# A change to a kernel

A Trainium2 kernel in raw Bass. Each change is traced through the code before it is run; then its result is given, and at the end why.

## The inputs

From the reference program:

~~~python
kernel_name = 'mk_gnn_preln_d2_gnn_r8_38e143'
~~~

The reference program's inputs, by name, type and shape:

~~~text
x: float32 [6250, 256]
src: int32 [100000]
dst: int32 [100000]
edge_attr_64: float32 [100000, 64]
edge_type_8: int32 [100000]
L0_gnn_G: float32 [256, 64]
L0_gnn_Wi: float32 [256, 256]
L0_gnn_bi: float32 [256]
L0_gnn_Wj: float32 [256, 256]
L0_gnn_bj: float32 [256]
L0_gnn_res_w1: float32 [3, 256, 256]
L0_gnn_res_b1: float32 [3, 256]
L0_gnn_res_w2: float32 [3, 256, 256]
L0_gnn_res_b2: float32 [3, 256]
L0_gnn_Wv: float32 [256, 256]
L0_gnn_bv: float32 [256]
L1_gnn_W_rel: float32 [3, 8, 256, 256]
L1_gnn_W_root: float32 [3, 256, 256]
L1_gnn_bias: float32 [3, 256]
~~~

## The kernel

This version passes the check below. Parts that the changes do not touch are left out, as marked.

~~~python
from contextlib import ExitStack
import concourse.bass as bass
from concourse import mybir
P = 128
N, E, D, RBF, REL, LAYERS, RES = 6250, 100000, 256, 64, 8, 3, 3
NT = -(-N // P)
NPAD = NT * P
TAILROWS = N - (NT - 1) * P
COLS = E // P // 4 * 4
REST = E - COLS * P
# ... lines 11 to 16 stand in the diff
BODY = 32
BODIES = NCH // BODY
SC, SW = 7 * P, 8 * P
SEGS = [28] + [n for k in range(8, 18) for n in (k - 7, 7)]
TOP = 1 << 30
BIG = 0x7F7FFFFF
DUMMY = TOP | 62 << 24
ADDR = 13_600
LN2 = 0.6931471805599453
EPS = 1e-5
def wait(eng, sem, value):
    if not isinstance(value, int):
        eng.wait_ge(sem, value)
        if eng.engine in (mybir.EngineType.Activation, mybir.EngineType.DVE, mybir.EngineType.Pool):
            eng.nop(nofuse=True)
    elif value > 0:
        eng.wait_ge(sem, value)
# ... lines 34 to 107 left out
class Program:
    def __init__(self, nc, ctx, a):
# ... lines 110 to 112 left out
        def sb(name, shape, dt=f32):
            return ctx.enter_context(nc.sbuf_tensor(name, shape, dt))
        self.xj_table = nc.dram_tensor("xj_table", [NPAD, D], f32, kind="Internal").ap()
        self.edges = nc.dram_tensor("edges", [E + P, FW], f32, kind="Internal").ap()
        self.xr = [nc.dram_tensor(f"xr{i}", [NPAD * REL, D], f32, kind="Internal").ap() for i in range(2)]
        self.X = sb("X", [P, NT * D])
        self.V = sb("V", [P, (NT + 1) * D])
        self.WT = sb("WT", [P, 9 * 512])
        self.R0 = sb("R0", [P, 2 * REL * D])
        self.GT = sb("GT", [P, D])
        self.bias9 = sb("bias9", [P, D])
        self.bcol = sb("bcol", [P, LAYERS * 2])
        self.b1, self.b1neg, self.b2 = (sb(n, [P, 2 * RES]) for n in ("b1", "b1neg", "b2"))
        self.roots = sb("roots", [P, LAYERS * 512])
        self.rows = sb("rows", [P, NCH], i32)
        self.node = sb("node", [P, NCH])
        self.flag_s, self.flag_d = sb("flag_s", [1, HALVES], i32), sb("flag_d", [1, HALVES], i32)
        self.iota = sb("iota", [P, P])
        self.ident = sb("ident", [P, P])
        self.ones = sb("ones", [P, P])
        self.lane = sb("lane", [P, 1])
        self.sign = sb("sign", [P, 1])
        self.epsc = sb("epsc", [P, 1])
        self.cnt = sb("cnt", [P, NT])
        self.padi = sb("padi", [P, NT], i32)
        self.padf = sb("padf", [P, NT])
        self.padm = sb("padm", [P, NT], u8)
        self.padkey = [sb(f"padkey{i}", [P, NT], i32) for i in range(2)]
        self.arena = sb("arena", [P, ADDR])
        self.at = 0
        K = [self.part(SW) for _ in range(4)]
        self.K0, self.K1, self.Z, self.E = K
        self.dkey = self.part(KC).bitcast(i32)
        self.shared = self.at
        self.bank = [ctx.enter_context(nc.psum_tensor(f"bank{i}", [P, 512], f32)) for i in range(4)]
        self.upper = ctx.enter_context(nc.psum_tensor("upper", [P, 2048], f32))
        self.bank += [self.upper[:, k * 512:(k + 1) * 512] for k in range(4)]
        self.wide = self.upper[:, 1024:2048]
        self.s_in = [self.sem(f"gathered{k}") for k in range(8)]
    def part(self, n):
        self.at += n
        assert self.at <= ADDR, self.at
        return self.arena[:, self.at - n:self.at]
    def sem(self, name):
        return self.ctx.enter_context(self.nc.semaphore(name))
    def count_step(self, dve, g, key, eq, counted):
        ALU = mybir.AluOpType
        wait(dve, counted, g - 1)
        self.nc.vector.tensor_scalar(eq[g % 2], key, self.iota[:, g:g + 1], 0.0, ALU.is_equal, ALU.add,
                                     accum_out=self.cnt[:, g:g + 1]).then_inc(counted, 1)
    def pads(self, dve, totals, ready, steps, keys):
        nc, ALU = self.nc, mybir.AluOpType
        dve.wait_ge(ready, 1)
        nc.vector.tensor_scalar(self.padi[:, :], totals, float(P - 1), None, ALU.add).then_inc(steps, 1)
# ... lines 167 to 179 left out
    def tile_flags(self, dve, flag, steps, base):
# ... lines 181 to 189 left out
        nc.vector.scalar_tensor_tensor(ne, t_f[:, 0:NCH], 1.0, ne, ALU.add, ALU.mult).then_inc(steps, 1)
# ... lines 191 to 193 left out
        for k in range(2):
            nc.vector.scalar_tensor_tensor(two[:, k, :], four[:, :, 2 * k + 1], 64.0, four[:, :, 2 * k], ALU.mult,
                                           ALU.add).then_inc(steps, 1)
        wait(dve, steps, base + 6)
        nc.vector.scalar_tensor_tensor(flag[:, :], two[:, 1, :], 4096.0, two[:, 0, :], ALU.mult, ALU.add).then_inc(steps, 1)
        wait(dve, steps, base + 7)
    def join_stats(self, dve, stats, mean, var, tmp, sem, base):
# ... lines 201 to 203 left out
        nc.vector.tensor_tensor(mean, s6[:, :, 1], s6[:, :, 4], ALU.add).then_inc(sem, 1)
# ... lines 205 to 207 left out
        nc.vector.tensor_tensor(var, s6[:, :, 2], s6[:, :, 5], ALU.add).then_inc(sem, 1)
        wait(dve, sem, base + 5)
        nc.vector.tensor_tensor(var, var, tmp, ALU.add).then_inc(sem, 1)
# ... lines 211 to 213 left out
    def prepare(self):
        nc, a, f32, i32 = self.nc, self.a, self.f32, self.i32
        ALU, ACT = mybir.AluOpType, mybir.ActivationFunctionType
        ds, bank = bass.ds, self.bank
        X, V, WT, R0, bias9 = self.X, self.V, self.WT, self.R0, self.bias9
        sem = self.sem
        s_pad, s_c = sem("p_pad"), sem("p_consts")
        s_x, s_ix, s_w, s_b = sem("p_x"), sem("p_indices"), sem("p_weights"), sem("p_biases")
# ... lines 222 to 225 left out
        s_h, s_e, s_l = sem("p_h"), sem("p_exp"), sem("p_log")
        s_xs, s_tr, s_xst, s_mm, s_out = (sem("p_xs"), sem("p_xs_transposed"), sem("p_xst"), sem("p_projected"),
                                          sem("p_outputs"))
        s_ab, s_e2, s_l2 = sem("p_abs"), sem("p_exp2"), sem("p_log2")
        s_xjo = sem("p_xj_rows")
        s_wr = [sem(f"p_xj_written{i}") for i in range(3)]
        s_fl = [sem(f"p_f_loaded{i}") for i in range(2)]
        s_ts = [sem(f"p_edges_written{i}") for i in range(2)]
        s_rp, s_zr, s_sg = sem("p_repacked"), sem("p_zero_rows"), sem("p_sign")
        self.at = self.shared
        self.eid, self.loc = self.part(NCH).bitcast(i32), self.part(NCH)
        src, typ = self.rows[:, 0:KC], self.node[:, 0:KC].bitcast(i32)
        dst = self.roots[:, 0:KC].bitcast(i32)
        fs = [self.part(PIECE * RBF) for _ in range(2)]
        ts = [self.part(PIECE * FW) for _ in range(2)]
        stats = self.part(6 * NT)
        mean, var, rstd, nmr, t0, t1 = (self.part(NT) for _ in range(6))
        eq = [V[:, 5120 + k * KC:5120 + k * KC + KC // 4].bitcast(self.u8) for k in range(2)]
        zt = self.part(FW)
        key, tmp, eidc = self.E[:, 0:KC], self.Z[:, 0:KC].bitcast(i32), self.K1[:, 0:KC].bitcast(i32)
        skey = self.K0[:, 0:KC].bitcast(i32)
        sort = Sort(self, "s")
        at = [0]
        def part(n):
            at[0] += n
            return R0[:, at[0] - n:at[0]]
        hb, eb, xsb, xst, lb = ([part(n) for _ in range(2)] for n in (D, D, D, D, 2 * D))
        xjo = [part(D) for _ in range(3)]
        squares = ([("L0_gnn_Wi", None), ("L0_gnn_Wj", None)] + [("L0_gnn_res_w1", k) for k in range(RES)]
                   + [("L0_gnn_res_w2", k) for k in range(RES)] + [("L0_gnn_Wv", None)])
        raw = [V[:, m * 512:(m + 1) * 512] for m in range(9)]
        rawg = V[:, 9 * 512:9 * 512 + D]
        slots = [(seg, k, min(q, n - k)) for seg, n in enumerate(SEGS) for q in [4 if seg else 7] for k in range(0, n, q)]
        slots += [(len(SEGS), 0, 0)]
        assert len(slots) <= NT
        with nc.Block() as block:
            @block.gpsimd
            def _(eng):
# ... lines 264 to 266 left out
                nc.gpsimd.memset(typ[:, COLS:KC], 0).then_inc(s_pad, 1)
                nc.gpsimd.memset(X[:, (NT - 1) * D:NT * D], 0.0).then_inc(s_pad, 1)
                nc.gpsimd.memset(bias9[:, :], 0.0).then_inc(s_pad, 1)
                nc.gpsimd.iota(eidc[:, 0:COLS], pattern=[[1, COLS]], base=TOP, channel_multiplier=COLS).then_inc(s_c, 1)
                nc.gpsimd.iota(eidc[:, COLS:COLS + 2], pattern=[[P, 2]], base=TOP + COLS * P, channel_multiplier=1).then_inc(s_c, 1)
                nc.gpsimd.iota(eidc[:, COLS + 2:KC], pattern=[[0, 2]], base=TOP + E, channel_multiplier=1).then_inc(s_c, 1)
                nc.gpsimd.iota(self.iota[:, :], pattern=[[1, P]], base=0, channel_multiplier=0, **big).then_inc(s_c, 1)
                nc.gpsimd.iota(self.lane[:, :], pattern=[[0, 1]], base=0, channel_multiplier=1, **big).then_inc(s_c, 1)
                for buf in (self.K0, self.K1, self.Z, self.E):
                    nc.gpsimd.iota(buf[:, SC:SW].bitcast(i32), pattern=[[0, P]], base=BIG, channel_multiplier=0).then_inc(s_c, 1)
                nc.gpsimd.iota(self.K0[:, KC:SC].bitcast(i32), pattern=[[0, SC - KC]], base=DUMMY + E,
                               channel_multiplier=1).then_inc(s_c, 1)
                nc.gpsimd.iota(self.padkey[0][:, :], pattern=[[0, NT]], base=TOP + (127 << 17) + E,
                               channel_multiplier=1).then_inc(s_c, 1)
                nc.gpsimd.iota(self.padkey[1][:, :], pattern=[[0, NT]], base=TOP + (255 << 16),
                               channel_multiplier=0).then_inc(s_c, 1)
                nc.gpsimd.iota(self.padi[:, :], pattern=[[1, NT]], base=0, channel_multiplier=0).then_inc(s_c, 1)
                nc.gpsimd.memset(self.ident[:, :], 0.0).then_inc(s_c, 1)
                nc.gpsimd.memset(self.ones[:, :], 1.0).then_inc(s_c, 1)
                nc.gpsimd.memset(self.epsc[:, :], EPS).then_inc(s_c, 1)
                nc.gpsimd.memset(V[:, NT * D:(NT + 1) * D], 0.0).then_inc(s_c, 1)
                nc.gpsimd.memset(zt, 0.0).then_inc(s_c, 1)
                for p in range(2):
                    nc.gpsimd.memset(ts[p], 0.0).then_inc(s_c, 1)
# ... lines 291 to 298 stand in the diff
                    n = PIECE if k < NPIECE else 2
# ... lines 300 to 305 stand in the diff
                    return a[name][0:COLS * P].rearrange("(p c) -> p c", c=COLS)
                sp.wait_ge(s_pad, 5)
                for name, to in (("src", src), ("dst", dst), ("edge_type_8", typ)):
                    sp.dma_start(to[:, 0:COLS], indices(name)).then_inc(s_ix, 16)
                    for c in range(2):
                        n = P if c == 0 else REST - P
                        first = COLS * P + c * P
                        sp.dma_start(to[0:n, COLS + c:COLS + c + 1],
                                     a[name][first:first + n].rearrange("(p c) -> p c", c=1)).then_inc(s_ix, 16)
                sp.dma_start(X[:, 0:(NT - 1) * D].rearrange("p (t d) -> p t d", d=D),
                             a["x"][0:(NT - 1) * P, :].rearrange("(t p) d -> p t d", p=P)).then_inc(s_x, 16)
                sp.dma_start(X[0:TAILROWS, (NT - 1) * D:NT * D], a["x"][(NT - 1) * P:N, :]).then_inc(s_x, 16)
                frows = a["edge_attr_64"][0:COLS * P, :].rearrange("(p c) r -> p (c r)", c=COLS)
                trows = self.edges[0:COLS * P, :].rearrange("(p c) w -> p (c w)", c=COLS)
                def load(k):
                    if k < NPIECE:
                        sp.dma_start(fs[k % 2], frows[:, k * PIECE * RBF:(k + 1) * PIECE * RBF]).then_inc(s_fl[k % 2], 16)
                    else:
                        for c in range(2):
                            n = P if c == 0 else REST - P
                            first = COLS * P + c * P
                            sp.dma_start(fs[k % 2][0:n, c * RBF:(c + 1) * RBF],
                                         a["edge_attr_64"][first:first + n, :]).then_inc(s_fl[k % 2], 16)
                load(0)
                load(1)
                for k in range(NPIECE + 1):
                    sp.wait_ge(s_rp, 2 * k + 2)
                    if k + 2 <= NPIECE:
                        load(k + 2)
                    if k < NPIECE:
                        sp.dma_start(trows[:, k * PIECE * FW:(k + 1) * PIECE * FW], ts[k % 2]).then_inc(s_ts[k % 2], 16)
                    else:
                        for c in range(2):
                            n = P if c == 0 else REST - P
                            first = COLS * P + c * P
                            sp.dma_start(self.edges[first:first + n, :], ts[k % 2][0:n, c * FW:(c + 1) * FW]).then_inc(s_ts[k % 2], 16)
                sp.wait_ge(s_c, 21)
                sp.dma_start(self.edges[E:E + P, :], zt).then_inc(s_zr, 16)
                sp.wait_ge(s_zr, 16)
                for p in range(2):
                    n = len(range(p, NPIECE + 1, 2))
                    sp.wait_ge(s_ts[p], 16 * (n + (1 if NPIECE % 2 == p else 0)))
            @block.scalar
            def _(act):
                for m, (name, k) in enumerate(squares):
                    w = a[name] if k is None else a[name][k, :, :]
                    act.dma_start(raw[m].rearrange("p (h k) -> p h k", h=2), w.rearrange("(h p) k -> p h k", p=P)).then_inc(s_w, 16)
                g4 = rawg.rearrange("p (h c r) -> p h c r", h=2, c=2)
                for c in range(2):
                    act.dma_start(g4[:, :, c, :], a["L0_gnn_G"].rearrange("(h p) r -> p h r", p=P)).then_inc(s_w, 16)
                wait(act, s_pad, 5)
                rows = [("L0_gnn_bi", 0), ("L0_gnn_bj", 1), ("L0_gnn_bv", 8)]
                for name, b in rows:
                    act.dma_start(bias9[b:b + 1, :], a[name].rearrange("(o d) -> o d", o=1)).then_inc(s_b, 16)
                for l in range(LAYERS):
                    for h in range(2):
                        act.dma_start(self.bcol[:, 2 * l + h:2 * l + h + 1],
                                      a["L1_gnn_bias"][l, h * P:(h + 1) * P].rearrange("(p o) -> p o", o=1)).then_inc(s_b, 16)
                for r in range(RES):
                    for h in range(2):
                        for to, name in ((self.b1, "L0_gnn_res_b1"), (self.b2, "L0_gnn_res_b2")):
                            act.dma_start(to[:, 2 * r + h:2 * r + h + 1],
                                          a[name][r, h * P:(h + 1) * P].rearrange("(p o) -> p o", o=1)).then_inc(s_b, 16)
                nc.scalar.preload_act_table_set("natural_log_exp_and_others")
                for m in range(9):
                    wait(act, s_wt, m + 1)
                    nc.scalar.activation(WT[:, m * 512:(m + 1) * 512], bank[m % 4][:, :], ACT.Copy).then_inc(s_wc, 1)
                wait(act, s_wt, 10)
                nc.scalar.activation(self.GT[:, :], bank[1][:, 0:D], ACT.Copy).then_inc(s_wc, 1)
                wait(act, s_agg, 7)
                wait(act, s_c, 21)
                nc.scalar.activation(t0, var, ACT.Ln, bias=self.epsc[:, 0:1]).then_inc(s_ln, 1)
                wait(act, s_ln, 1)
                nc.scalar.activation(rstd, t0, ACT.Exp, scale=-0.5).then_inc(s_exp, 1)
                wait(act, s_nw, 5)
                wait(act, s_wc, 10)
                def front(t):
                    p = t % 2
                    wait(act, s_xs, t - 1)
                    nc.scalar.activation(hb[p], X[:, t * D:(t + 1) * D], ACT.Relu, bias=nmr[:, t:t + 1],
                                         scale=rstd[:, t:t + 1]).then_inc(s_h, 1)
                    wait(act, s_h, t + 1)
                    nc.scalar.activation(eb[p], hb[p], ACT.Exp, scale=-1.0).then_inc(s_e, 1)
                    wait(act, s_e, t + 1)
                    nc.scalar.activation(eb[p], eb[p], ACT.Ln, bias=1.0).then_inc(s_l, 1)
                def turned(t):
                    wait(act, s_tr, t + 1)
                    wait(act, s_mm, t - 1)
                    nc.scalar.activation(xst[t % 2], bank[t % 2][:, 0:D], ACT.Copy).then_inc(s_xst, 1)
                def back(t):
                    p = t % 2
                    wait(act, s_mm, t + 1)
                    wait(act, s_out, t - 1)
                    nc.scalar.activation(lb[p], bank[2 + p][:, :], ACT.Abs).then_inc(s_ab, 1)
                    wait(act, s_ab, t + 1)
                    nc.scalar.activation(lb[p], lb[p], ACT.Exp, scale=-1.0).then_inc(s_e2, 1)
                    wait(act, s_e2, t + 1)
                    nc.scalar.activation(lb[p], lb[p], ACT.Ln, bias=1.0).then_inc(s_l2, 1)
                def write(t):
                    wait(act, s_xjo, t + 1)
                    act.dma_start(self.xj_table[t * P:(t + 1) * P, :], xjo[t % 3]).then_inc(s_wr[t % 3], 16)
                front(0)
                for t in range(NT + 2):
                    if t + 1 < NT:
                        front(t + 1)
                    if t < NT:
                        turned(t)
                    if 1 <= t <= NT:
                        back(t - 1)
                    if t >= 3:
                        write(t - 3)
                write(NT - 1)
                for k in range(3):
                    wait(act, s_wr[k], 16 * len(range(k, NT, 3)))
            @block.tensor
            def _(pe):
                pe.wait_ge(s_w, 16 * 11)
                pe.wait_ge(s_c, 21)
                for m in range(9):
                    wait(pe, s_wc, m - 3)
                    for kh in range(2):
                        for nh in range(2):
                            last = nc.tensor.transpose(bank[m % 4][:, kh * D + nh * P:kh * D + nh * P + P],
                                                       raw[m][:, nh * D + kh * P:nh * D + kh * P + P], self.ident[:, :])
                    last.then_inc(s_wt, 1)
                pe.wait_ge(s_wc, 6)
                for nh in range(2):
                    last = nc.tensor.transpose(bank[1][:, nh * P:(nh + 1) * P], rawg[:, nh * P:(nh + 1) * P], self.ident[:, :])
                last.then_inc(s_wt, 1)
                pe.wait_ge(s_cnt, NT)
                nc.tensor.matmul(self.bank[5][:, 0:NT], self.ones[:, :], self.cnt[:, :], start=True, stop=True).then_inc(s_tot, 1)
                pe.wait_ge(s_wc, 10)
                pe.wait_ge(s_b, 16 * 21)
                def front(t, p):
                    pe.wait_ge(s_xs, t + 1)
                    wait(pe, s_xst, t - 1)
                    for h in range(2):
                        last = nc.tensor.transpose(bank[p][:, h * P:(h + 1) * P], xsb[p][:, h * P:(h + 1) * P], self.ident[:, :])
                    last.then_inc(s_tr, 1)
                def back(t, p):
                    pe.wait_ge(s_xst, t + 1)
                    wait(pe, s_out, t - 1)
                    out = bank[2 + p]
                    for mh in range(2):
                        o = out[:, mh * P:(mh + 1) * P]
                        nc.tensor.matmul(o, bias9[:, mh * P:(mh + 1) * P], self.ident[:, 0:1].to_broadcast([P, P]),
                                         start=(mh == 0), stop=False, skip_group_check=True)
                        for k in range(2):
                            nc.tensor.matmul(o, WT[:, k * D + mh * P:k * D + mh * P + P], xst[p][:, k * P:(k + 1) * P],
                                             start=False, stop=True, skip_group_check=True)
                    o = out[:, D:2 * D]
                    nc.tensor.matmul(o, self.ident[:, 1:2].to_broadcast([P, P]), bias9[:, :], start=False, stop=False,
                                     skip_group_check=True)
                    for k in range(2):
                        last = nc.tensor.matmul(o, xst[p][:, k * P:(k + 1) * P], WT[:, 512 + k * D:512 + (k + 1) * D],
                                                start=False, stop=True, skip_group_check=True)
                    last.then_inc(s_mm, 1)
                for t in range(NT + 1):
                    if t < NT:
                        front(t, t % 2)
                    if t:
                        back(t - 1, (t - 1) % 2)
                    if t + 1 < len(slots) and slots[t + 1][1] == 0:
                        sort.switch(pe, slots[t + 1][0])
            @block.vector
            def _(dve):
                wait(dve, s_ix, 16 * 9)
                wait(dve, s_c, 21)
                wait(dve, s_pad, 5)
                nc.vector.tensor_scalar(tmp, src, 7, None, ALU.logical_shift_right).then_inc(s_ip, 1)
                nc.vector.tensor_copy(self.wide[:, SC:SW], self.K0[:, SC:SW]).then_inc(s_ip, 1)
                for k in range(2):
                    keys = self.padkey[k][:, :]
                    nc.vector.scalar_tensor_tensor(keys, self.padi[:, :], 24, keys, ALU.logical_shift_left,
                                                   ALU.bitwise_or).then_inc(s_sg, 1)
                wait(dve, s_sg, 2)
                nc.vector.tensor_copy(self.padi[:, 0:1], self.lane[:, :]).then_inc(s_sg, 1)
                wait(dve, s_sg, 3)
                nc.vector.tensor_scalar(self.padi[:, 1:2], self.padi[:, 0:1], 1, None, ALU.bitwise_and).then_inc(s_sg, 1)
                wait(dve, s_sg, 4)
                nc.vector.tensor_scalar(self.sign[:, :], self.padi[:, 1:2], 2.0, -1.0, ALU.mult, ALU.add).then_inc(s_sg, 1)
                wait(dve, s_sg, 5)
                nc.vector.scalar_tensor_tensor(skey, src, 17, eidc, ALU.logical_shift_left, ALU.bitwise_or).then_inc(s_ip, 1)
                wait(dve, s_ip, 3)
                nc.vector.tensor_copy(key, tmp).then_inc(s_ip, 1)
                wait(dve, s_ip, 4)
                for g in range(NT):
                    self.count_step(dve, g, key, eq, s_cnt)
                nc.vector.tensor_scalar(tmp, dst, P - 1, None, ALU.bitwise_and).then_inc(s_ip, 1)
                nc.vector.scalar_tensor_tensor(eidc, src, float(REL), typ, ALU.mult, ALU.add).then_inc(s_ip, 1)
# ... lines 496 to 500 left out
                wait(dve, s_ip, 9)
                nc.vector.tensor_scalar(self.dkey, tmp, TOP, None, ALU.bitwise_or).then_inc(s_ip, 1)
                wait(dve, s_ip, 10)
                wait(dve, s_x, 32)
                for t in range(NT):
                    nc.vector.bn_stats(stats[:, 6 * t:6 * t + 6], X[:, t * D:(t + 1) * D]).then_inc(s_st, 1)
                wait(dve, s_st, NT)
                self.join_stats(dve, stats, mean, var, t0, s_agg, 0)
                self.pads(dve, self.bank[5][:, 0:NT], s_tot, s_pads, self.padkey[0][:, :])
                wait(dve, s_exp, 1)
                nc.vector.tensor_tensor(t1, rstd, rstd, ALU.mult).then_inc(s_nw, 1)
                wait(dve, s_nw, 1)
                nc.vector.scalar_tensor_tensor(t1, var, EPS, t1, ALU.add, ALU.mult).then_inc(s_nw, 1)
                wait(dve, s_nw, 2)
                nc.vector.tensor_scalar(t1, t1, -0.5, 1.5, ALU.mult, ALU.add).then_inc(s_nw, 1)
                wait(dve, s_nw, 3)
                nc.vector.tensor_tensor(rstd, rstd, t1, ALU.mult).then_inc(s_nw, 1)
# ... lines 518 to 547 stand in the diff
                wait(dve, s_flag, 2)
                nc.vector.tensor_copy(self.loc, self.K1[:, 0:NCH].bitcast(i32)).then_inc(s_flag, 1)
                wait(dve, s_flag, 3)
                self.tile_flags(dve, self.flag_s, s_flag, 3)
    def tile_end(self, pe, flag, q, s_pair, s_tile, s_taken, seed, use=None):
        with pe.If(flag > 0):
            pe.wait_ge(s_pair, q + 1)
            pe.sem_inc(s_tile, 1)
            if use:
                with pe.If(flag > 1):
                    use(flag)
            pe.wait_ge(s_taken, flag)
            seed(flag)
    def flags(self, pe, table, q):
        word = pe.value_load(table[0:1, bass.ds(q, 1)], min_val=0, max_val=(1 << 24) - 1)
        return [((word >> (6 * k)) & 63).with_bounds(min_val=0, max_val=NT) for k in range(4)]
    def interactions(self):
        nc, f32, i32 = self.nc, self.f32, self.i32
        ALU, ACT = mybir.AluOpType, mybir.ActivationFunctionType
        ds, bank, sem = bass.ds, self.bank, self.sem
        V = self.V
        self.at = self.shared + 2 * NCH
        FR = [self.part(4 * FW) for _ in range(8)]
        xj = [self.R0[:, k * 4 * D:(k + 1) * 4 * D] for k in range(4)]
        msg = [self.part(2 * D) for _ in range(4)]
        hot = [self.part(4 * P) for _ in range(4)]
# ... lines 574 to 579 left out
        s_tr, s_ft, s_mm, s_msg, s_hot = sem("m_f_transposed"), sem("m_ft"), sem("m_filters"), sem("m_msg"), sem("m_hot")
        s_agg, s_tile, s_taken = sem("m_agg"), sem("m_tile"), sem("m_taken")
        s_cnt, s_tot, s_pads, s_list = sem("m_counted"), sem("m_totals"), sem("m_pads"), sem("m_list")
        with nc.Block() as block:
            @block.gpsimd
            def _(eng):
                nc.gpsimd.iota(self.K0[:, KC:SC].bitcast(i32), pattern=[[0, SC - KC]], base=DUMMY + E,
                               channel_multiplier=1).then_inc(s_init, 1)
                def filters(g):
                    for k in range(8):
                        H, j = 2 * g + k // 4, k % 4
                        if j == 0:
                            wait(eng, s_tr, H - 8 + 1)
                            wait(eng, s_msg, 2 * (H - 8) + 2)
                        eng.indirect_dma_start(out=FR[H % 8][:, j * FW:(j + 1) * FW], out_offset=None, in_=self.edges,
                                               in_offset=bass.IndirectOffsetOnAxis(ap=self.eid[:, 4 * H + j:4 * H + j + 1], axis=0)).then_inc(s_fr[H % 8], 16)
                def atoms(g):
                    for k in range(8):
                        H, j = 2 * g + k // 4, k % 4
                        if j == 0:
                            wait(eng, s_fr[H % 8], 64 * (H // 8 + 1))
                            wait(eng, s_msg, 2 * (H - 4) + 2)
                        eng.indirect_dma_start(out=xj[H % 4][:, j * D:(j + 1) * D], out_offset=None, in_=self.xj_table,
# ... lines 603 to 610 left out
            def _(pe):
                def seed(t):
                    nc.tensor.matmul(bank[0][:, 0:D], self.ident[:, :], V[:, ds(t * D, D)], start=True, stop=True,
                                     skip_group_check=True)
                def transposes(i, h):
# ... lines 616 to 622 left out
                    last.then_inc(s_tr, 1)
# ... lines 624 to 667 left out
            def _(act):
                with act.Fori(0, NT) as t:
                    wait(act, s_tile, t + 1)
                    nc.scalar.activation(V[:, ds(t * D, D)], bank[0][:, 0:D], ACT.Copy).then_inc(s_taken, 1)
            @block.vector
            def _(dve):
                iota = self.iota[:, :].unsqueeze(1).to_broadcast([P, 4, P])
                at_seg = [0, 0]
                def evacuate(H):
                    wait(dve, s_tr, H + 1)
# ... lines 678 to 726 left out
    def finish(self):
        nc, f32, i32 = self.nc, self.f32, self.i32
        ALU, ACT = mybir.AluOpType, mybir.ActivationFunctionType
        ds, bank, sem = bass.ds, self.bank, self.sem
        X, V, WT, R0, bias9 = self.X, self.V, self.WT, self.R0, self.bias9
        self.at = 0
        part = self.part
        t1, H = part(1024), part(1024)
        xts = part(1024)
        xro = [part(REL * D) for _ in range(2)]
        rst = part(48)
# ... lines 738 to 745 left out
        s_wr = [sem(f"f_rel_written{i}") for i in range(2)]
# ... lines 747 to 749 left out
        with nc.Block() as block:
            @block.sync
            def _(sp):
                for k in range(2):
                    sp.dma_start(R0[:, k * REL * D:(k + 1) * REL * D].rearrange("p (r d) -> p r d", d=D),
                                 self.a["L1_gnn_W_rel"][0, :, k * P:(k + 1) * P, :].rearrange("r p d -> p r d")).then_inc(s_rel0, 16)
                for k in range(LAYERS):
                    sp.dma_start(self.roots[:, k * 512:(k + 1) * 512].rearrange("p (h d) -> p h d", h=2),
                                 self.a["L1_gnn_W_root"][k, :, :].rearrange("(h p) d -> p h d", p=P)).then_inc(s_rel0, 16)
                def write(b):
                    for j in range(tiles(b)):
                        t = 4 * b + j
                        sp.wait_ge(s_ea, 2 * (t + 1))
                        sp.wait_ge(s_ev, 2 * (t + 1))
                        sp.dma_start(xr2[ds(t * P, P), :], xro[j % 2]).then_inc(s_wr[j % 2], 16)
                with sp.Fori(0, NBLK - 1) as b:
                    write(b)
                write(NBLK - 1)
                sp.wait_ge(s_wr[0], 16 * (NT - NT // 2))
                sp.wait_ge(s_wr[1], 16 * (NT // 2))
            @block.tensor
            def _(pe):
# ... lines 772 to 792 left out
                def chain(b, before):
                    nb = tiles(b)
                    vb = V[:, ds(4 * b * D, nb * D)].rearrange("p (t k n) -> p k t n", k=2, n=P)
# ... lines 796 to 846 left out
            def _(act):
                nc.scalar.preload_act_table_set("natural_log_exp_and_others")
                def evac(b, j):
                    t = 4 * b + j
                    if not isinstance(t, int) or t >= 2:
                        wait(act, s_wr[j % 2], 16 * (2 * b + j // 2))
# ... lines 853 to 855 left out
                def chain(b, before):
                    nb = tiles(b)
                    n = nb * P
                    for r in range(RES):
# ... lines 860 to 863 left out
                        for mh in range(2):
                            nc.scalar.activation(t1[:, mh * 512:mh * 512 + n], bank[mh][:, 0:n], ACT.Abs,
                                                 bias=self.b1[:, 2 * r + mh:2 * r + mh + 1]).then_inc(s_abs, 1)
                        both = t1.rearrange("p (k n) -> p k n", k=2)[:, :, 0:n]
                        wait(act, s_abs, 7 * b + 2 * r + 2)
                        nc.scalar.activation(both, both, ACT.Exp, scale=-1.0).then_inc(s_exp, 1)
                        wait(act, s_exp, 4 * b + r + 1)
                        nc.scalar.activation(both, both, ACT.Ln, bias=1.0).then_inc(s_log, 1)
# ... lines 872 to 875 left out
                    vb = V[:, ds(4 * b * D, nb * D)].rearrange("p (t k n) -> p k t n", k=2, n=P)
# ... lines 877 to 879 left out
                    nc.scalar.activation(both, both, ACT.Exp, scale=-1.0).then_inc(s_exp, 1)
                    wait(act, s_exp, 4 * b + 4)
                    nc.scalar.activation(both, both, ACT.Ln, bias=1.0).then_inc(s_log, 1)
# ... lines 883 to 885 left out
                    nc.scalar.activation(rst[:, 0:nb], rst[:, 12:12 + nb],
                                         ACT.Ln, bias=self.epsc[:, 0:1]).then_inc(s_lv, 1)
                    wait(act, s_lv, b + 1)
                    nc.scalar.activation(rst[:, 0:nb], rst[:, 0:nb], ACT.Exp, scale=-0.5).then_inc(s_r0, 1)
                    wait(act, s_nw, 5 * b + 5)
                    wait(act, s_h, 4 * b + 4)
                    for j in range(nb):
                        nc.scalar.activation(t1[:, j * D:(j + 1) * D], X[:, ds((4 * b + j) * D, D)], ACT.Relu,
                                             bias=rst[:, 4 + j:5 + j], scale=rst[:, j:j + 1]).then_inc(s_h2, 1)
                    for j in range(nb):
                        t = 4 * b + j
                        wait(act, s_xt, t + 1)
                        nc.scalar.activation(V[:, ds(t * D, D)], xts[:, j * D:(j + 1) * D], ACT.Copy).then_inc(s_vt, 1)
# ... lines 899 to 906 left out
            def _(dve):
                def evac(b, j):
                    t = 4 * b + j
                    if not isinstance(t, int) or t >= 2:
                        wait(dve, s_wr[j % 2], 16 * (2 * b + j // 2))
# ... lines 912 to 914 left out
                def chain(b, before):
                    nb = tiles(b)
                    n = nb * P
                    vb = V[:, ds(4 * b * D, nb * D)].rearrange("p (t k n) -> p k t n", k=2, n=P)
                    for r in range(RES):
# ... lines 920 to 924 left out
                        for mh in range(2):
                            last = nc.vector.scalar_tensor_tensor(H[:, mh * 512:mh * 512 + n], bank[mh][:, 0:n],
                                                                  self.b1neg[:, 2 * r + mh:2 * r + mh + 1],
                                                                  t1[:, mh * 512:mh * 512 + n], ALU.max, ALU.add)
# ... lines 929 to 932 left out
                        for mh in range(2):
                            last = nc.vector.scalar_tensor_tensor(vb[:, mh, :, :],
                                                                  bank[mh][:, 0:n].rearrange("p (t n) -> p t n", n=P),
                                                                  self.b2[:, 2 * r + mh:2 * r + mh + 1], vb[:, mh, :, :],
                                                                  ALU.add, ALU.add)
# ... lines 938 to 940 left out
                    for mh in range(2):
                        last = nc.vector.scalar_tensor_tensor(H[:, mh * 512:mh * 512 + n].rearrange("p (t n) -> p t n", n=P),
                                                              vb[:, mh, :, :], 0.0,
                                                              t1[:, mh * 512:mh * 512 + n].rearrange("p (t n) -> p t n", n=P),
                                                              ALU.max, ALU.add)
# ... lines 946 to 948 left out
                    for j in range(nb):
# ... lines 950 to 952 left out
                        nc.vector.tensor_tensor(xt, xt, bank[2 + j % 2][:, 0:D], ALU.add).then_inc(s_x, 1)
# ... lines 954 to 962 left out
                    nc.vector.scalar_tensor_tensor(w_, rst[:, 12:12 + nb], EPS, w_, ALU.add, ALU.mult).then_inc(s_nw, 1)
                    wait(dve, s_nw, 5 * b + 2)
                    nc.vector.tensor_scalar(w_, w_, -0.5, 1.5, ALU.mult, ALU.add).then_inc(s_nw, 1)
# ... lines 966 to 978 left out
                nc.vector.tensor_tensor(self.b2[:, :], self.b2[:, :], bank[7][:, 0:2 * RES], ALU.add).then_inc(s_c1, 1)
# ... lines 980 to 987 left out
    def relational_layer(self, l):
        nc, a, f32, i32 = self.nc, self.a, self.f32, self.i32
        ALU, ACT = mybir.AluOpType, mybir.ActivationFunctionType
        ds, bank, sem = bass.ds, self.bank, self.sem
        X, V = self.X, self.V
        last_layer = l == LAYERS - 1
        self.at = 0
        ring = [self.part(4 * D) for _ in range(8)]
        hot = [self.WT[:, k * 4 * P:(k + 1) * 4 * P] for k in range(8)]
        xro = [self.part(REL * D) for _ in range(2)]
        xts = self.part(D)
# ... lines 999 to 1002 left out
        nm = f"r{l}_"
# ... lines 1004 to 1010 left out
        def block_of(b):
            n = min(4, NT - 4 * b)
            return n * P, V[:, 4 * b * D:(4 * b + n) * D].rearrange("p (t k n) -> p k t n", k=2, n=P)
        def keep(eng, copy, mh):
            for b in range(NBLK):
                n, vb = block_of(b)
                wait(eng, s_rp, b + 1)
                copy(vb[:, mh, :, :], bank[1 + b % 2 * 3 + mh][:, 0:n].rearrange("p (t n) -> p t n", n=P)).then_inc(s_re[mh], 1)
        if last_layer:
            s_kept, s_res, s_out = sem(nm + "kept"), sem(nm + "residual"), sem(nm + "out")
        else:
            s_w, s_ea = sem(nm + "weights"), sem(nm + "rel_out")
            s_wr = [sem(f"{nm}written{i}") for i in range(2)]
        with nc.Block() as block:
            @block.sync
            def _(sp):
                if not last_layer:
                    for k in range(2):
                        sp.dma_start(rel[:, k * REL * D:(k + 1) * REL * D].rearrange("p (r d) -> p r d", d=D),
                                     a["L1_gnn_W_rel"][l + 1, :, k * P:(k + 1) * P, :].rearrange("r p d -> p r d")).then_inc(s_w, 16)
                    def write(t, p):
                        sp.wait_ge(s_ea, 4 * t + 15)
                        sp.dma_start(nxt[ds(t * P, P), :], xro[p]).then_inc(s_wr[p], 16)
                    with sp.Fori(0, NT // 2) as i:
# ... lines 1035 to 1037 left out
                    sp.wait_ge(s_wr[0], 16 * (NT - NT // 2))
                    sp.wait_ge(s_wr[1], 16 * (NT // 2))
                    sp.wait_ge(s_w, 32)
                else:
                    G = 7
                    with sp.Fori(0, NT // G - 1) as i:
                        sp.wait_ge(s_res, i + 1)
                        sp.dma_start(a["out"][ds(i * G * P, G * P), :].rearrange("(t p) d -> p t d", p=P),
                                     X[:, ds(i * G * D, G * D)].rearrange("p (t d) -> p t d", d=D)).then_inc(s_out, 16)
                    sp.wait_ge(s_res, NT // G)
                    sp.dma_start(a["out"][(NT - G) * P:(NT - 1) * P, :].rearrange("(t p) d -> p t d", p=P),
                                 X[:, (NT - G) * D:(NT - 1) * D].rearrange("p (t d) -> p t d", d=D)).then_inc(s_out, 16)
                    sp.dma_start(a["out"][(NT - 1) * P:N, :], X[0:TAILROWS, (NT - 1) * D:NT * D]).then_inc(s_out, 16)
                    sp.wait_ge(s_out, 16 * (NT // G + 1))
            @block.gpsimd
            def _(eng):
                for c in range(NCH):
                    H, j = divmod(c, 4)
                    if j == 0:
                        wait(eng, s_agg, 4 * (H - 8) + 4)
                    eng.indirect_dma_start(out=ring[H % 8][:, j * D:(j + 1) * D], out_offset=None, in_=table,
                                           in_offset=bass.IndirectOffsetOnAxis(ap=self.rows[:, c:c + 1], axis=0)).then_inc(s_in[H % 8], 16)
            @block.vector
            def _(dve):
# ... lines 1062 to 1068 left out
                if last_layer:
                    G = 7
                    wait(dve, s_kept, NT + 2)
                    with dve.Fori(0, NT // G) as i:
                        xg = X[:, ds(i * G * D, G * D)]
                        nc.vector.tensor_tensor(xg, xg, V[:, ds(i * G * D, G * D)], ALU.add).then_inc(s_res, 1)
            @block.scalar
            def _(act):
                def take(t):
                    wait(act, s_tile, t + 1)
                    for mh in range(2):
                        last = nc.scalar.activation(V[:, ds(t * D + mh * P, P)], bank[0][:, mh * P:(mh + 1) * P], ACT.Relu,
                                                    bias=self.bcol[:, 2 * l + mh:2 * l + mh + 1])
                    last.then_inc(s_taken, 1)
                def out(t, p):
                    if last_layer:
                        wait(act, s_mr, t + 1)
                        wait(act, s_xt, t + 2)
                        nc.scalar.activation(V[:, ds(t * D, D)], bank[1][:, 0:D], ACT.Copy).then_inc(s_kept, 1)
                        return
                    for c in range(4):
                        wait(act, s_mr, 4 * t + c + 1)
                        if c == 0:
                            if not isinstance(t, int):
                                wait(act, s_wr[p], 8 * (t - p))
                            elif t >= 2:
                                wait(act, s_wr[p], 16 * (t // 2))
                        nc.scalar.activation(xro[p][:, c * 512:(c + 1) * 512], bank[4 + c][:, :], ACT.Copy).then_inc(s_ea, 1)
                def hand(t):
                    wait(act, s_taken, t + 1)
                    nc.scalar.activation(xts, V[:, ds(t * D, D)], ACT.Copy).then_inc(s_xt, 1)
# ... lines 1100 to 1117 left out
            def _(pe):
                def seed(t):
                    nc.tensor.matmul(bank[0][:, 0:D], self.ident[:, :], V[:, ds(t * D, D)], start=True, stop=True,
# ... lines 1121 to 1166 left out
    def skewed(self, eng, front, back):
        front(0, 0)
        front(1, 1)
        back(0, 0)
        front(2, 0)
        back(1, 1)
        with eng.Fori(1, NT // 2) as i:
            front(2 * i + 1, 1)
            back(2 * i, 0)
            front(2 * i + 2, 0)
            back(2 * i + 1, 1)
        back(NT - 1, 0)
# ... lines 1179 to 1204 left out
~~~

## The check

Each version is built for the chip and then run in the instruction-level simulator with its race detector on. The run must end, and the outputs must be finite and agree with the reference within bounds. A version can fail by a data race, a semaphore race, a deadlock, NaN or inf, wrong values, a read of memory that it has not written, or a refusal by the build. The simulator fills memory that was never written with NaN and refuses most reads of bytes that still belong to an earlier tile.

## Change 1, to the kernel above

~~~diff
--- before.py
+++ after.py
@@ -11,6 +11,7 @@
 KC = COLS + 4
 PIECE = 20
 NPIECE = COLS // PIECE
+EARLY = 12
 FW = RBF + 2
 NCH = 832
 HALVES = NCH // 4
@@ -291,8 +292,7 @@
                 wait(eng, s_c, 20)
                 nc.gpsimd.affine_select(out=self.ident[:, :], in_=self.ident[:, :], compare_op=ALU.not_equal, fill=1.0, base=0,
                                         pattern=[[-1, P]], channel_multiplier=1).then_inc(s_c, 1)
-                wait(eng, s_ix, 16 * 9)
-                for k in range(NPIECE + 1):
+                def repack(k):
                     p = k % 2
                     wait(eng, s_fl[p], 16 * (k // 2 + 1) if k < NPIECE else 16 * (k // 2 + 2))
                     wait(eng, s_ts[p], 16 * (k // 2))
@@ -300,6 +300,27 @@
                     out = ts[p].rearrange("p (c w) -> p c w", w=FW)[:, 0:n, :]
                     nc.gpsimd.tensor_copy(out[:, :, 0:RBF], fs[p].rearrange("p (c r) -> p c r", r=RBF)[:, 0:n, :]).then_inc(s_rp, 1)
                     nc.gpsimd.tensor_copy(out[:, :, RBF].bitcast(i32), dst[:, k * PIECE:k * PIECE + n]).then_inc(s_rp, 1)
+                def front(t, p):
+                    wait(eng, s_l, t + 1)
+                    wait(eng, s_tr, t - 1)
+                    nc.gpsimd.scalar_tensor_tensor(xsb[p], hb[p], -LN2, eb[p], ALU.add, ALU.add).then_inc(s_xs, 1)
+                def back(t, p):
+                    wait(eng, s_l2, t + 1)
+                    wait(eng, s_wr[t % 3], 16 * (t // 3))
+                    nc.gpsimd.scalar_tensor_tensor(xjo[t % 3], bank[2 + p][:, D:2 * D], 0.0, lb[p][:, D:2 * D],
+                                                   ALU.max, ALU.add).then_inc(s_xjo, 1)
+                    nc.gpsimd.scalar_tensor_tensor(V[:, t * D:(t + 1) * D], bank[2 + p][:, 0:D], 0.0, lb[p][:, 0:D],
+                                                   ALU.max, ALU.add).then_inc(s_out, 1)
+                wait(eng, s_ix, 16 * 9)
+                for k in range(EARLY):
+                    repack(k)
+                for t in range(NT + 1):
+                    if t < NT:
+                        front(t, t % 2)
+                    if EARLY + t <= NPIECE:
+                        repack(EARLY + t)
+                    if t >= 1:
+                        back(t - 1, (t - 1) % 2)
             @block.sync
             def _(sp):
                 def indices(name):
@@ -518,30 +539,14 @@
                 wait(dve, s_nw, 4)
                 nc.vector.scalar_tensor_tensor(nmr, mean, -1.0, rstd, ALU.mult, ALU.mult).then_inc(s_nw, 1)
                 wait(dve, s_wc, 10)
-                def front(t, p):
-                    wait(dve, s_l, t + 1)
-                    wait(dve, s_tr, t - 1)
-                    nc.vector.scalar_tensor_tensor(xsb[p], hb[p], -LN2, eb[p], ALU.add, ALU.add).then_inc(s_xs, 1)
                 def sort_slot(t):
                     seg, first, n = slots[t]
                     if seg == len(SEGS):
                         sort.listed(dve, seg)
                     for k in range(n):
                         sort.substep(dve, seg, first + k)
-                def back(t, p):
-                    wait(dve, s_l2, t + 1)
-                    wait(dve, s_wr[t % 3], 16 * (t // 3))
-                    nc.vector.scalar_tensor_tensor(xjo[t % 3], bank[2 + p][:, D:2 * D], 0.0, lb[p][:, D:2 * D],
-                                                   ALU.max, ALU.add).then_inc(s_xjo, 1)
-                    nc.vector.scalar_tensor_tensor(V[:, t * D:(t + 1) * D], bank[2 + p][:, 0:D], 0.0, lb[p][:, 0:D],
-                                                   ALU.max, ALU.add).then_inc(s_out, 1)
-                for t in range(NT + 2):
-                    if t < NT:
-                        front(t, t % 2)
-                    if t < len(slots):
-                        sort_slot(t)
-                    if t >= 2:
-                        back(t - 2, t % 2)
+                for t in range(len(slots)):
+                    sort_slot(t)
                 listed = self.E[:, 0:NCH].bitcast(i32)
                 nc.vector.tensor_scalar(self.eid, listed, (1 << 17) - 1, None, ALU.bitwise_and).then_inc(s_flag, 1)
                 nc.vector.tensor_scalar(self.K1[:, 0:NCH].bitcast(i32), listed, 17, P - 1, ALU.logical_shift_right, ALU.bitwise_and).then_inc(s_flag, 1)
~~~

### Trace

1. The hunks in order.
Hunk 1 adds `EARLY = 12`.
Hunk 2 turns the Pool repack loop into `def repack(k)`; it touches `fs`, `ts`, `dst`, `s_fl`, `s_ts`, `s_rp`.
Hunk 3 adds `front` and `back` to the `@block.gpsimd` stream. They read `hb`, `eb`, `lb`, `bank[2 + p]`, write `xsb`, `xjo`, `V`, wait on `s_l`, `s_tr`, `s_l2`, `s_wr`, and increment `s_xs`, `s_xjo`, `s_out`. An interleaved loop over `NT + 1` trips follows.
Hunk 4 removes the same `front` and `back` from the `@block.vector` stream and leaves `for t in range(len(slots)): sort_slot(t)`.

2. Constants. N = 6250, so NT = 49. E // P = 781, and 781 // 4 * 4 = 780, so COLS = 780, KC = 784, NPIECE = 39. REST = 100000 - 99840 = 160. `repack` runs k = 0..11 early, then `EARLY + t <= NPIECE` gives k = 12..39 for t = 0..27. All 40 pieces are covered once, in order.

3. Operands of the new `front` on Pool: `nc.gpsimd.scalar_tensor_tensor(xsb[p], hb[p], -LN2, eb[p], ALU.add, ALU.add)`. The line `hb, eb, xsb, xst, lb = ([part(n) for _ in range(2)] for n in (D, D, D, D, 2 * D))` with `part` returning `R0[:, ...]` puts all three tensors in SBUF, fp32, 256 columns. Memory is legal for Pool here. Whether Pool offers this opcode is not settled by a printed line; the passing code uses it only on the Vector engine.

4. Operands of the new `back` on Pool: `nc.gpsimd.scalar_tensor_tensor(xjo[t % 3], bank[2 + p][:, D:2 * D], 0.0, lb[p][:, D:2 * D], ALU.max, ALU.add)`. Where does `bank[2 + p]` live? The constructor says `self.bank = [ctx.enter_context(nc.psum_tensor(f"bank{i}", [P, 512], f32)) for i in range(4)]`, and `prepare` takes `ds, bank = bass.ds, self.bank`. With p = 0 or 1 the operand is bank2 or bank3, which are PSUM tensors.
Nothing in `prepare` rebinds `bank` to SBUF in the printed lines, and PE writes `out = bank[2 + p]` by matmul, which can only land in PSUM. So the input is PSUM for certain.
The Trainium skill's PSUM page states that GpSimd has no PSUM read or write port, and that an operation of that engine with a PSUM operand fails the compiler back end's verifier with "GPSIMD Instructions cannot access PSUM". The second instruction of `back`, reading `bank[2 + p][:, 0:D]`, has the same defect.
The calls are unconditional: `if t >= 1: back(t - 1, (t - 1) % 2)` emits them for 49 tiles. The instruction is present in the program whatever the schedule, so this is met while the version is built.

5. Does the old form escape the same rule? There `nc.vector.scalar_tensor_tensor` read one PSUM tensor and one SBUF tensor; the Vector engine may take one PSUM tensor input. Only the engine change breaks it.

6. Remaining places, first the Pool order against deadlock. The repack at k = 12 needs `s_fl[0]` at 16 * 7 = 112, and SP loads k = 12 after `s_rp` reaches 2 * 10 + 2 = 22, which Pool delivers at k = 10. `s_ts[0]` at 96 needs six writes of even pieces 0..10, issued after those repacks. `front` and `back` wait on nothing that SP's loop over the pieces produces, so SP does not close a cycle.

7. ACT, PE and Pool handshakes. ACT at t = 0 runs front(0), front(1), turned(0); `turned(0)` waits `s_tr` 1, from PE front(0), after `s_xs` 1 from Pool front(0), which waits `s_l` 1. On its trip 1 ACT runs front(2), whose `wait(act, s_xs, 1)` is already met, then turned(1) and back(0).
Pool trip 1 runs front(1), repack(13), back(0), the last waiting `s_l2` 1 from ACT back(0). ACT turned(1) needs PE front(1), which needs `s_xs` 2 from Pool front(1), issued ahead of Pool back(0). PE back(0) follows PE front(1). That order makes progress.
Trip 2: ACT front(3) waits `s_xs` 2; Pool front(2) waits `s_l` 3 and `s_tr` 1. Fine as well.
Last trip: t = 49 gives Pool back(48), matching ACT back(48) on its own trip 49.

8. `xjo` recycling. Pool back(t) waits `s_wr[t % 3]` at 16 * (t // 3). For t = 3, ACT must have issued write(0), which ACT issues on its trip 3 after back(2). Pool back(3) is on Pool trip 4, and ACT back(3) on ACT trip 4 follows write(0). No cycle.

9. PE's `sort.switch` calls and the Vector engine. PE calls `sort.switch(pe, slots[t + 1][0])` on tile trips, while the Vector engine now runs slots without the tile pacing. `Sort` stands in lines left out, so what semaphore joins them is not shown. The Vector stream waits on nothing that Pool produces inside the loop in the printed lines, so PE can advance through Pool's tiles.

10. Ordering of removed waits: `s_wc` 10 and `s_nw` 5. The old Vector `front` came after `wait(dve, s_wc, 10)`. `xsb` on Pool is guarded by `s_l`, which ACT reaches only after its own `wait(act, s_wc, 10)` and `wait(act, s_nw, 5)`, so the V region holding `raw` is finished before Pool back writes V. For the `eq` buffers at V column 5120 and beyond, PE's `pe.wait_ge(s_cnt, NT)` stands before any projected tile, and back needs `s_mm` through ACT's `s_l2`. That closes the new writer against the old readers.

11. Forecast. The PSUM operand of step 4 is certain on every schedule and is met at the build, before any simulated run. The handshakes examined give no earlier fault, and the unseen `Sort` lines cannot alter where bank2 and bank3 live. The version should be refused by the build for a Pool instruction with a PSUM input.

Verdict before the run: the build refuses it (chance of passing: 2 in 100).

### Result

The version was refused by the build.

~~~text
ValueError: I-129: Engine Pool is invalid for TensorScalarPtr instruction. Must be DVE. A scalar_tensor_tensor runs only on the Vector engine (DVE), and the compiler refuses the program. Use nc.vector.scalar_tensor_tensor
  line 1187, in build: p.prepare()
  line 263, in prepare: @block.gpsimd
  line 319, in _: front(t, t % 2)
  line 306, in front: nc.gpsimd.scalar_tensor_tensor(xsb[p], hb[p], -LN2, eb[p], ALU.add, ALU.add).then_inc(s_xs, 1)
~~~

## Trying a fix

The message rejects `front(0, 0)` on Pool: `scalar_tensor_tensor` becomes TensorScalarPtr, which only the Vector engine accepts. Step 3 left that opcode open; the build stops there, before the PSUM operand of step 4. Change 1 set it off by replacing `nc.vector` with `nc.gpsimd` in `front`; both instructions of `back` repeat the slip and also read `bank[2 + p]`. A repair has to give Pool two-input additions over SBUF only. The scalar engine can supply the rest: ln(0.5e + 0.5) equals ln(e + 1) - LN2, and `Relu` can carry both PSUM halves into `xjo` and `V`. Pool then adds `lb` in place. Returning `front` and `back` to Vector would mend the opcode too, but it undoes the move.

~~~diff
--- before.py
+++ after.py
@@ -253,4 +253,6 @@
         hb, eb, xsb, xst, lb = ([part(n) for _ in range(2)] for n in (D, D, D, D, 2 * D))
         xjo = [part(D) for _ in range(3)]
+        halfc = part(1)
+        s_half = sem("p_half")
         squares = ([("L0_gnn_Wi", None), ("L0_gnn_Wj", None)] + [("L0_gnn_res_w1", k) for k in range(RES)]
                    + [("L0_gnn_res_w2", k) for k in range(RES)] + [("L0_gnn_Wv", None)])
@@ -288,4 +290,5 @@
                 nc.gpsimd.memset(V[:, NT * D:(NT + 1) * D], 0.0).then_inc(s_c, 1)
                 nc.gpsimd.memset(zt, 0.0).then_inc(s_c, 1)
+                nc.gpsimd.memset(halfc, 0.5).then_inc(s_half, 1)
                 for p in range(2):
                     nc.gpsimd.memset(ts[p], 0.0).then_inc(s_c, 1)
@@ -304,12 +307,10 @@
                     wait(eng, s_l, t + 1)
                     wait(eng, s_tr, t - 1)
-                    nc.gpsimd.scalar_tensor_tensor(xsb[p], hb[p], -LN2, eb[p], ALU.add, ALU.add).then_inc(s_xs, 1)
+                    nc.gpsimd.tensor_tensor(xsb[p], hb[p], eb[p], ALU.add).then_inc(s_xs, 1)
                 def back(t, p):
                     wait(eng, s_l2, t + 1)
-                    wait(eng, s_wr[t % 3], 16 * (t // 3))
-                    nc.gpsimd.scalar_tensor_tensor(xjo[t % 3], bank[2 + p][:, D:2 * D], 0.0, lb[p][:, D:2 * D],
-                                                   ALU.max, ALU.add).then_inc(s_xjo, 1)
-                    nc.gpsimd.scalar_tensor_tensor(V[:, t * D:(t + 1) * D], bank[2 + p][:, 0:D], 0.0, lb[p][:, 0:D],
-                                                   ALU.max, ALU.add).then_inc(s_out, 1)
+                    nc.gpsimd.tensor_tensor(xjo[t % 3], xjo[t % 3], lb[p][:, D:2 * D], ALU.add).then_inc(s_xjo, 1)
+                    vt = V[:, t * D:(t + 1) * D]
+                    nc.gpsimd.tensor_tensor(vt, vt, lb[p][:, 0:D], ALU.add).then_inc(s_out, 1)
                 wait(eng, s_ix, 16 * 9)
                 for k in range(EARLY):
@@ -400,4 +401,5 @@
                 nc.scalar.activation(rstd, t0, ACT.Exp, scale=-0.5).then_inc(s_exp, 1)
                 wait(act, s_nw, 5)
+                wait(act, s_half, 1)
                 wait(act, s_wc, 10)
                 def front(t):
@@ -409,5 +411,5 @@
                     nc.scalar.activation(eb[p], hb[p], ACT.Exp, scale=-1.0).then_inc(s_e, 1)
                     wait(act, s_e, t + 1)
-                    nc.scalar.activation(eb[p], eb[p], ACT.Ln, bias=1.0).then_inc(s_l, 1)
+                    nc.scalar.activation(eb[p], eb[p], ACT.Ln, bias=halfc, scale=0.5).then_inc(s_l, 1)
                 def turned(t):
                     wait(act, s_tr, t + 1)
@@ -418,4 +420,8 @@
                     wait(act, s_mm, t + 1)
                     wait(act, s_out, t - 1)
+                    wait(act, s_xjo, t - 1)
+                    wait(act, s_wr[t % 3], 16 * (t // 3))
+                    nc.scalar.activation(xjo[t % 3], bank[2 + p][:, D:2 * D], ACT.Relu)
+                    nc.scalar.activation(V[:, t * D:(t + 1) * D], bank[2 + p][:, 0:D], ACT.Relu)
                     nc.scalar.activation(lb[p], bank[2 + p][:, :], ACT.Abs).then_inc(s_ab, 1)
                     wait(act, s_ab, t + 1)
~~~

Pool keeps only SBUF additions, and `R0` has room: 3840 columns plus one of 4096. `s_l2` comes from a later activation than both `Relu` writes, and `s_out` still holds PE off the bank. The `xjo` wait moves to the scalar engine, after `write(t - 3)` was issued, so it closes no cycle. The remaining risk is the left-out sorting and flag code, now free of tile pacing on Vector, which might share a buffer; a pass is the likelier outcome. Chance of passing: 73 in 100.

The patched version passed the check.

The pass confirms that Pool takes all three additions in SBUF, that the 0.5 form keeps the values within bounds, and that the left-out sorting code bears the lost pacing; the patched version was not run on a chip. The patch cures the fault. It gives up part of the move: the maximum and the LN2 step go to the scalar engine, with two more activations per tile. No run tested `wait(act, s_xjo, t - 1)` alone.

## Why change 1 failed

The deciding rule comes from the build: an opcode belongs to particular engines, and a scalar_tensor_tensor has to be issued by the Vector engine whatever memory its operands lie in. Before the change the same lines stood in the Vector stream, which met that rule. The twelve early repacks use `tensor_copy`, which Pool accepts, so the first tile's `front` was the first call to break it.

On a chip. The build refuses this version, so no program exists and nothing reaches a chip.

The trace in hindsight. The refusal was forecast by a wrong cause. Step 4 decided it, on `back`'s PSUM operand, but the build stopped at `front`, whose operands are all in SBUF, before `back` was reached. Step 3 met the real question ("Whether Pool offers this opcode") and left it open; the message settles it.

The end of the fourth step is false: "so this is met while the version is built"; the build never got to that operand. Step 11 is false: "refused by the build for a Pool instruction with a PSUM input"; the refusal is for the opcode.

The label of step 10 is false, though its ordering argument holds on the printed lines: "removed waits: `s_wc` 10 and `s_nw` 5". The line `wait(dve, s_wc, 10)` stays in the diff, and the `s_nw` 5 wait is the scalar engine's. The waits that leave the Vector stream are on `s_l`, `s_tr`, `s_l2` and `s_wr`.

The PSUM fault rests on the skill page; no run reached it, and the patched version no longer has those reads on Pool. Step 9 rested on unseen `Sort` lines.

To carry over. When an instruction moves to another engine, check first that the new engine accepts that opcode at all, then its operands' memories; here scalar_tensor_tensor was refused on Pool even with every operand in SBUF.
